# A change to a kernel

A Trainium2 kernel in raw Bass. Each change is traced through the code before it is run; then its result is given, and at the end why.

## The inputs

From the reference program:

~~~python
kernel_name = 'mk_recurrent_d1_jaxref_r8_0bddac'
_drawn_inputs = setup_inputs
def setup_inputs(seed: int=0):
    np.random.seed(seed)
    _w = jnp.asarray
    def _L0_attn_setup():
        import jax, jax.numpy as jnp
        import numpy as np
        DIM = 256
        HEADS = 32
        WINDOW = 8
        B = 4
        N = 197
        def _local_mask(w, n):
            i = jnp.arange(n)[:, None]
            j = jnp.arange(n)[None, :]
            d = jnp.abs(i - j).astype(jnp.float32)
            in_win = (j >= i - w) & (j < i + w)
            return jnp.where(in_win, (w - d / 2.0) / w, 0.0)
        key = jax.random.key(seed)
        k1, k2, k3, k4 = jax.random.split(key, 4)
        x = jax.random.normal(k1, (B, N, DIM), dtype=jnp.float32)
        qkv_w = jax.random.normal(k2, (3 * DIM, DIM), dtype=jnp.float32) * 0.02
        proj_w = jax.random.normal(k3, (DIM, DIM), dtype=jnp.float32) * 0.02
        proj_b = jax.random.normal(k4, (DIM,), dtype=jnp.float32) * 0.02
        return {'x': x, 'qkv_w': qkv_w, 'proj_w': proj_w, 'proj_b': proj_b}
    _L0_attn_in = _L0_attn_setup()
    def _L0_ffn_setup():
        import jax, jax.numpy as jnp
        import numpy as np
        SEQ, BS, D, F, E = (128, 2, 256, 256, 8)
        key = jax.random.key(seed)
        ks = jax.random.split(key, 8)
        s = 0.02
        return {'hidden_states': jax.random.normal(ks[0], (SEQ, BS, D), jnp.float32), 'router_w': jax.random.normal(ks[1], (D, E), jnp.float32) * s, 'gate_w': jax.random.normal(ks[2], (E, D, F), jnp.float32) * s, 'up_w': jax.random.normal(ks[3], (E, D, F), jnp.float32) * s, 'down_w': jax.random.normal(ks[4], (E, F, D), jnp.float32) * s, 'shared_gate_w': jax.random.normal(ks[5], (D, F), jnp.float32) * s, 'shared_up_w': jax.random.normal(ks[6], (D, F), jnp.float32) * s, 'shared_down_w': jax.random.normal(ks[7], (F, D), jnp.float32) * s}
    _L0_ffn_in = _L0_ffn_setup()
    _d = {'L0_attn_x': _L0_attn_in['x'], 'L0_attn_qkv_w': _L0_attn_in['qkv_w'], 'L0_attn_proj_w': _L0_attn_in['proj_w'], 'L0_attn_proj_b': _L0_attn_in['proj_b'], 'L0_ffn_router_w': _L0_ffn_in['router_w'], 'L0_ffn_gate_w': _L0_ffn_in['gate_w'], 'L0_ffn_up_w': _L0_ffn_in['up_w'], 'L0_ffn_down_w': _L0_ffn_in['down_w'], 'L0_ffn_shared_gate_w': _L0_ffn_in['shared_gate_w'], 'L0_ffn_shared_up_w': _L0_ffn_in['shared_up_w'], 'L0_ffn_shared_down_w': _L0_ffn_in['shared_down_w']}
    _x0 = _d['L0_attn_x']
    _d['L0_attn_x'] = jax.random.normal(jax.random.fold_in(jax.random.key(seed), 1), (8, 512, 256), dtype=_x0.dtype)
    del _x0
    return _d
def setup_inputs(seed=0):
    import zlib
    import numpy as np
    out = dict(_drawn_inputs(seed))
    spreads = {}
    factors = {'L0_attn_qkv_w': 8.0,
     'L0_attn_proj_w': 8.0,
     'L0_attn_proj_b': 8.0,
     'L0_ffn_router_w': 8.0,
     'L0_ffn_gate_w': 8.0,
     'L0_ffn_up_w': 8.0,
     'L0_ffn_down_w': 8.0,
     'L0_ffn_shared_gate_w': 8.0,
     'L0_ffn_shared_up_w': 8.0,
     'L0_ffn_shared_down_w': 8.0}
    for name, (base, spread) in spreads.items():
        noise = np.random.default_rng([zlib.crc32(name.encode()), seed]).standard_normal(out[name].shape)
        drawn = base * np.exp(spread * noise) if base else spread * noise
        out[name] = jnp.asarray(drawn.astype(out[name].dtype))
    for name, factor in factors.items():
        out[name] = (out[name] * factor).astype(out[name].dtype)
    return out
~~~

## The kernel

This version passes the check below. Parts that the changes do not touch are left out, as marked.

~~~python
from contextlib import ExitStack
import numpy as np
import concourse.bass as bass
from concourse import mybir
F32 = mybir.dt.float32
BF16 = mybir.dt.bfloat16
I32 = mybir.dt.int32
U32 = mybir.dt.uint32
ALU = mybir.AluOpType
ACT = mybir.ActivationFunctionType
AX = mybir.AxisListType.X
P = 128
BATCH, SEQ, C = 8, 512, 256
H, HD = 32, 8
WIN = 8
NTOK = BATCH * SEQ
T = NTOK // P
KC = C // P
E, F = 8, 256
NT = T + E - 1
NX = NT
EPS = 1e-5
NEG = -3e38
QB = 32
KW = QB + 2 * WIN - 1
KP = 64
HS = 4
G = H // HS
U = NTOK // (2 * QB)
UB = SEQ // (2 * QB)
HALF = 256
KH = HALF + 2 * WIN
NH = NTOK // HALF
UH = HALF // (2 * QB)
PADW = WIN + SEQ + 24
VC = HS * HD
VQ = C // HS
VW = VC + 1
VE = C + E
BW = G * KW
GROUPS = ((0, 4), (4, 12), (12, 20), (20, 28), (28, 32))
BT = SEQ // P
LN = ((0, BT), (BT, T))
SENDS = 4
ROUTE = BATCH
SENT = ROUTE + 2
SPS = 5
E0 = SENT + 8
NP = (NT + 1) // 2
EARLY = 4
MB = 4
CT = 2
NC = T // CT
LAST = U + 2
C_STEP = E0 + NP + 2
C_ID = 0
C_M = C_ID + P
C_BIAS = C_M + KW
C_HEAD = C_BIAS + C
C_STAY = C_HEAD + HS
C_TRI, C_ONE = C_STAY, C_STAY + P
C_FIRST = C_ONE + P
C_TILE = C_FIRST + E
C_MASK = C_TILE + NT
C_END = C_MASK + 6 * KW
def constants(bias):
# ... lines 67 to 78 left out
    key = np.arange(KW)[None, :]
    kinds = (band & (key >= WIN), band, band, band, band, band & (key < QB + WIN))
    c[:, C_MASK:] = np.concatenate([np.where(k, 0.0, NEG) for k in kinds], 1)
    return c
def block_of(n, i):
    return n // 2 * 4 + n % 2 + 2 * i
def mask_kind(n):
    return 0 if n % UB == 0 else 2 if n % UB == UB - 1 else 1
def first_key(n):
    return n // UB * PADW + block_of(n, 0) % (SEQ // QB) * QB
def pair_at(n, lag):
    p = n - E0 - lag
    return [i for i in (2 * p, 2 * p + 1) if 0 <= i < NX]
def jobs_of(n):
    if n == -1:
        return [("tp", 0), ("tp", 1), ("q", 0), ("k0", 0), ("k1", 0)]
    found = []
    h = n // UH + 1
    if h < NH and n % UH == 0:
        found += [("q", h), ("k0", h)]
    if h < NH and n % UH == 1:
        found.append(("k1", h))
    if 1 <= n < BATCH:
        found += [("tp", 2 * n), ("tp", 2 * n + 1)]
    if n == ROUTE:
        found.append(("cnt", 0))
    found += [("xc", i) for i in pair_at(n, 2)]
    found += [("xb", i) for i in pair_at(n, 1)]
    found += [("xa", i) for i in pair_at(n, 0)[:1]]
    if n < U and n % UB < 6:
        found.append((("sg", "su", "sg", "su", "sd", "sd")[n % UB], n))
    found += [("xa", i) for i in pair_at(n, 0)[1:]]
    if n < BATCH:
        found += [("v", t) for t in range(n * BT, n * BT + BT)]
    if n >= 4 and n % 2 == 0 and (n - 4) // 2 < T:
        found.append(("pr", (n - 4) // 2))
    return found
def silu_at(n):
    return [c for c in range(NC) if max(C_STEP + 1 + c, 2 * BT * (c // 2) + 5 + c % 2) == n]
def result_at(n):
    return [c for c in range(NC) if max(C_STEP + 2 + c, 4 * c + 6) == n]
ORDER = [job for n in range(-1, LAST + 1) for job in jobs_of(n)]
JOB = {job: k for k, job in enumerate(ORDER)}
def build(nc, x, wqkv_d, wproj_d, router_w, gate_w, up_w, down_w, sgate_w, sup_w, sdown_w,
          const, out, v_dram, xs_dram, ys_dram):
    ctx = ExitStack()
    with ctx:
        def sb(name, shape, dt=F32):
            return ctx.enter_context(nc.sbuf_tensor(name, shape, dt))
        def sem(name):
            return ctx.enter_context(nc.semaphore(name))
        X = sb("X", [P, T, C])
        xnT = sb("xnT", [P, BATCH, KC, PADW])
        SH0 = sb("SH0", [P, 4, C])
        qBD = [sb(f"qBD{i}", [P, KC, HALF // QB, HS, QB]) for i in range(2)]
        kBD = [sb(f"kBD{i}", [P, KC, HS, KH]) for i in range(2)]
        Sx = [sb(f"Sx{i}", [P, 2 * G, KP]) for i in range(3)]
        PTs = [sb(f"PTs{i}", [P, 2, KC, 2, P]) for i in range(2)]
        vS = [sb(f"vS{i}", [P, BT, VE]) for i in range(2)]
        VB = [sb(f"VB{i}", [P, 2, 2, HS, 2 * VW]) for i in range(2)]
        O = sb("O", [P, KC, 2, HS, HD])
        OT = [sb(f"OT{i}", [P, KC * 2, 2, QB]) for i in range(2)]
        mx = [sb(f"mx{i}", [P, 2 * G]) for i in range(3)]
        rs = [sb(f"rs{i}", [P, KC, 2, HS]) for i in range(2)]
        wqkv = sb("wqkv", [P, KC, 3 * C + E])
        wp = sb("wp", [P, KC, C])
        wsgu = sb("wsgu", [P, KC, 2 * F])
        wsdn = sb("wsdn", [P, KC, C])
        tg = sb("tg", [P, SEQ])
        ag = sb("ag", [P, SEQ])
        hTs = sb("hTs", [P, KC, SEQ])
        EB = sb("EB", [P, 2 * KC * 2 * F + 2 * KC * C])
        S0 = sb("S0", [P, EARLY, C])
        blank = sb("blank", [P, C])
        egu = EB[:, 0:2 * KC * 2 * F].rearrange("p (b k f) -> p b k f", b=2, k=KC)
        edn = EB[:, 2 * KC * 2 * F:].rearrange("p (b k c) -> p b k c", b=2, k=KC)
        stage = sb("stage", [P, 4, C])
        xT = sb("xT", [P, 2, KC, P])
        et = sb("et", [P, F])
        ea = sb("ea", [P, 2, F])
        ehT = sb("ehT", [P, 2, KC, P])
        yb = sb("yb", [P, 3, C])
        cst = sb("cst", [P, C_STAY])
        identb = sb("identb", [P, P], BF16)
        maskb = sb("maskb", [P, 6, HS, KW], BF16)
        slot = sb("slot", [P, T], U32)
        cnt = sb("cnt", [P, 5, E])
# ... lines 166 to 177 left out
        Y = [EB[:, i * CT * C:(i + 1) * CT * C] for i in range(3)]
        XR = [EB[:, (3 + i) * CT * C:(4 + i) * CT * C] for i in range(3)]
        ident = cst[:, C_ID:C_ID + P]
        mw = cst[:, C_M:C_M + KW]
        bias = cst[:, C_BIAS:C_BIAS + C]
        tri = rcst[:, C_TRI - C_STAY:C_TRI - C_STAY + P]
        ones = rcst[:, C_ONE - C_STAY:C_ONE - C_STAY + P]
        maskf = rcst[:, C_MASK - C_STAY:].rearrange("p (m k) -> p m k", m=6)
        psS = ctx.enter_context(nc.psum_tensor("psS", [P, 2, 512], F32))
        psV = ctx.enter_context(nc.psum_tensor("psV", [P, KC, 512], F32))
        psM = [ctx.enter_context(nc.psum_tensor(f"psM{i}", [P, 512], F32)) for i in range(MB)]
        def shared_rows(t):
            b, k = divmod(t, SEQ // P)
            rows = SH0 if b == 0 else xnT[:, b - 1].rearrange("p k c -> p (k c)")[:, 0:4 * C].rearrange("p (t c) -> p t c", c=C)
            return rows[:, k:k + CT, :]
        s_x = [sem(f"s_x{i}") for i in range(len(GROUPS))]
        s_const, s_wq, s_ws, s_wr, s_fill, s_zero, s_cast, s_one, s_pad = (
            sem("s_" + n) for n in ("const", "wq", "ws", "wr", "fill", "zero", "cast", "one", "pad"))
        s_dve, s_bn, s_var, s_sqrt = (sem("s_" + n) for n in ("dve", "bn", "var", "sqrt"))
        n_xn, n_xT, n_lgc = (sem("n_" + n) for n in ("xn", "xT", "lgc"))
        r_sc, r_tanh, r_sce, r_oh, r_cnt, r_slot, r_row, r_tab = (
            sem("r_" + n) for n in ("sc", "tanh", "sce", "oh", "cnt", "slot", "row", "tab"))
        r_scat = [sem(f"r_scat{i}") for i in range(SENDS)]
        m_full = [sem(f"m_full{i}") for i in range(MB)]
        a_qk, a_S, a_mul, a_max, a_sub, a_exp, a_PT, a_V, a_PV, a_rec, a_nrm, a_OT, a_s = (
            sem("a_" + n) for n in ("qk", "S", "mul", "max", "sub", "exp", "PT", "V", "PV", "rec", "nrm", "OT", "s"))
        x_v, x_vd = ([sem(f"x_{n}{i}") for i in range(2)] for n in ("v", "vd"))
        f_tg, f_ag, f_hT, f_sh = (sem("f_" + n) for n in ("tg", "ag", "hT", "sh"))
        b_in, b_wd, b_st = ([sem(f"b_{n}{i}") for i in range(k)] for n, k in (("in", 4), ("wd", 2), ("st", 3)))
        b_wg = [sem(f"b_wg{i}") for i in range(2)]
        b_xT, b_et, b_ea, b_hT, b_y = (sem("b_" + n) for n in ("xT", "et", "ea", "hT", "y"))
        d_y, d_x, d_st = ([sem(f"d_{n}{i}") for i in range(3)] for n in ("y", "x", "st"))
        d_z, d_t, d_w, d_g, d_o = (sem("d_" + n) for n in ("z", "t", "w", "g", "o"))
        x_tiles = x.rearrange("(t p) c -> p t c", p=P)
        out_v = out.rearrange("(t p) c -> p t c", p=P)
        def attended(t):
            return S0[:, t:t + 1, :] if t < EARLY else X[:, t:t + 1, :]
        def full(eng, job):
            eng.wait_ge(m_full[JOB[job] % MB], JOB[job] // MB + 1)
            return psM[JOB[job] % MB]
        def freed(eng, job):
            kind, i = job
            if kind in ("q", "k0", "k1"):
                eng.wait_ge(a_qk, 3 * i + ("q", "k0", "k1").index(kind) + 1)
            elif kind == "cnt":
                eng.wait_ge(r_cnt, 1)
            elif kind == "tp":
# ... lines 225 to 227 left out
            elif kind == "v":
                eng.wait_ge(a_V, i + 1)
            elif kind == "xb":
                eng.wait_ge(b_hT, i + 1)
# ... lines 232 to 239 left out
            else:
                eng.wait_ge(a_s, i + 1)
        block = ctx.enter_context(nc.Block())
        @block.sync
        def _(sp):
# ... lines 245 to 256 left out
            for lo, hi in ((0, WIN), (WIN + SEQ, PADW)):
                sp.dma_start(v_rows[lo:hi], blank[0:hi - lo, :].unsqueeze(1).broadcast_to([hi - lo, BATCH, C])).then_inc(s_pad, 16)
            sp.wait_ge(s_zero, 2)
            sp.wait_ge(s_one, 1)
            def fill(i):
                n_r = min(4, NT - 4 * i)
                sp.dma_start(xs_dram[i * 4 * P:(i * 4 + n_r) * P, :].rearrange("(p r) c -> p r c", r=n_r),
                             blank[:, :].unsqueeze(1).broadcast_to([P, n_r, C])).then_inc(s_fill, 16)
            def keep_v(b):
                sp.wait_ge(a_V, BT * (b + 1))
                at = b * PADW + WIN
                sp.dma_start(v_dram[at:at + SEQ, :].rearrange("(t p) c -> p t c", p=P), vS[b % 2][:, :, 0:C]).then_inc(x_vd[b % 2], 16)
            def spread_v(n):
                b = n // UB
                sp.wait_ge(x_vd[b % 2], 16 * (b // 2 + 1))
                if n == 0:
                    sp.wait_ge(s_pad, 16 * 2)
                if n >= 2:
                    sp.wait_ge(a_PV, n - 1)
                at = first_key(n)
                for h in range(HS):
                    sp.dma_start(VB[n % 2][QB * h:QB * h + QB, :, :, h, 1:1 + VQ].rearrange("p i k c -> p (i k) c"),
                                 v_dram[at:at + P, h * VQ:(h + 1) * VQ].rearrange("(a p) c -> p a c", p=QB)).then_inc(x_v[n % 2], 16)
            def expert(i):
                return sp.value_load(etabi[0:1, i:i + 1], min_val=0, max_val=E - 1)
            def load_weights(i):
                e = expert(i)
                if i >= 2:
                    full(sp, ("xb", i - 2))
                for w, c0 in ((gate_w, 0), (up_w, F)):
                    sp.dma_start(egu[:, i % 2, :, c0:c0 + F],
                                 w[bass.ds(e, 1)].rearrange("e (k p) f -> p (e k) f", p=P)).then_inc(b_wg[i % 2], 16)
            def load_down(i):
                e = expert(i)
                if i >= 2:
                    full(sp, ("xc", i - 2))
                sp.dma_start(edn[:, i % 2, :, :],
                             down_w[bass.ds(e, 1)].rearrange("e (k p) c -> p (e k) c", p=P)).then_inc(b_wd[i % 2], 16)
            def load_rows(i):
                if i >= 4:
                    full(sp, ("xa", i - 4))
                sp.dma_start(stage[:, i % 4, :], xs_dram[i * P:(i + 1) * P, :]).then_inc(b_in[i % 4], 16)
            def load_x(c):
                b = c % 3
                if c == 0:
                    full(sp, ("xc", NX - 1))
                if c >= 3:
                    sp.wait_ge(d_st[b], 16 * (c // 3))
                sp.dma_start(XR[b].rearrange("p (t c) -> p t c", t=CT), x_tiles[:, c * CT:(c + 1) * CT, :]).then_inc(d_x[b], 16)
            def store(c):
                b = c % 3
                sp.wait_ge(d_o, c + 1)
                sp.dma_start(out_v[:, c * CT:(c + 1) * CT, :], XR[b].rearrange("p (t c) -> p t c", t=CT)).then_inc(d_st[b], 16)
# ... lines 310 to 343 left out
        def _(pool):
# ... lines 345 to 356 left out
            nc.gpsimd.tensor_copy(identb[:, :], ident).then_inc(s_cast, 1)
            nc.gpsimd.tensor_copy(maskb[:, :, :, :], maskf.unsqueeze(2).broadcast_to([P, 6, HS, KW])).then_inc(s_cast, 1)
            def scatter(t):
                pool.wait_ge(r_row, t + 1)
                pool.indirect_dma_start(xs_dram, bass.IndirectOffsetOnAxis(ap=slot[:, t:t + 1], axis=0),
                                        X[:, t, :], None).then_inc(r_scat[t // (T // SENDS)], 16)
            def subtract(n):
                pool.wait_ge(a_max, n + 1)
                s = Sx[n % 3][:, :, 0:KW]
                nc.gpsimd.tensor_tensor(s, s, mx[n % 3][:, :].unsqueeze(2).broadcast_to([P, 2 * G, KW]),
                                        ALU.subtract).then_inc(a_sub, 1)
            def gather(c):
                b = c % 3
                if c == 0:
                    for k in range(3):
                        pool.wait_ge(b_st[k], 16 * len(range(k, NX, 3)))
                if c >= 3:
                    pool.wait_ge(d_w, c - 2)
                for k in range(CT):
                    t = c * CT + k
                    pool.indirect_dma_start(Y[b][:, k * C:(k + 1) * C], None, ys_dram,
                                            bass.IndirectOffsetOnAxis(ap=slot[:, t:t + 1], axis=0)).then_inc(d_y[b], 16)
            def combine(c):
                b = c % 3
                z = shared_rows(c * CT).rearrange("p t c -> p (t c)")
                pool.wait_ge(d_y[b], 16 * CT * (c // 3 + 1))
                pool.wait_ge(f_sh, c + 1)
                nc.gpsimd.tensor_tensor(z, Y[b], z, ALU.add).then_inc(d_z, 1)
# ... lines 385 to 402 left out
        def _(act):
            def copy(dst, src):
                return nc.scalar.activation(dst, src, ACT.Copy)
            def rows_of(k):
                ps = full(act, ("tp", k))
                if k == 0:
                    act.wait_ge(s_zero, 1)
                b, t = divmod(2 * k, BT)
                at = WIN + t * P
                copy(xnT[:, b, :, at:at + 2 * P], ps[:, :].rearrange("p (k c) -> p k c", k=KC)).then_inc(n_xT, 1)
            def qk_out(kind, h):
                ps = full(act, (kind, h))
                if h == 0:
                    act.wait_ge(s_zero, 2)
                if h >= 2:
                    act.wait_ge(a_S, UH * (h - 1))
                if kind == "q":
                    q = ps[:, :].rearrange("p (k b q) -> p k b q", k=KC, q=QB)
                    for i in range(HS):
                        last = nc.scalar.activation(qBD[h % 2][:, :, :, i, :], q, ACT.Copy, scale=cst[:, C_HEAD + i:C_HEAD + i + 1])
                else:
                    j = int(kind[1])
                    for i in range(HS):
                        rows = slice(32 * i, 32 * i + 32)
                        last = copy(kBD[h % 2][rows, j, i, :], ps[rows, 0:KH])
                last.then_inc(a_qk, 1)
            def exps(n):
                act.wait_ge(a_sub, n + 1)
                s = Sx[n % 3][:, :, 0:KW]
                nc.scalar.activation(s, s, ACT.Exp).then_inc(a_exp, 1)
            def v_out(t):
                ps, b = full(act, ("v", t)), t // BT
                if b >= 2:
                    act.wait_ge(x_vd[b % 2], 16 * (b // 2))
                    act.wait_ge(n_lgc, b - 1)
                copy(vS[b % 2][:, t % BT, :], ps[:, 0:VE]).then_inc(a_V, 1)
            def shared(kind, n):
                k, b = n % UB, n // UB
                ps = full(act, (kind, n))
                if kind == "sg":
                    g = 2 * b + k // 2
                    if g >= 1:
                        act.wait_ge(f_ag, g)
                    nc.scalar.activation(tg[:, :], ps[:, :], ACT.Tanh, scale=0.5).then_inc(f_tg, 1)
                if kind == "sd":
                    copy(shared_rows(b * 4 + (k - 4) * 2), ps[:, :].rearrange("p (t c) -> p t c", c=C)).then_inc(f_sh, 1)
            def x_out(i):
                ps = full(act, ("xa", i))
                if i >= 2:
                    full(act, ("xb", i - 2))
                copy(xT[:, i % 2, :, :], ps[:, 0:C].rearrange("p (k c) -> p k c", k=KC)).then_inc(b_xT, 1)
            def gate_out(i):
                ps = full(act, ("xb", i))
                if i >= 1:
                    act.wait_ge(b_ea, i)
                nc.scalar.activation(et[:, :], ps[:, 0:F], ACT.Tanh, scale=0.5).then_inc(b_et, 1)
            def y_out(i):
                ps = full(act, ("xc", i))
                if i >= 3:
                    act.wait_ge(b_st[i % 3], 16 * (i // 3))
                copy(yb[:, i % 3, :], ps[:, 0:C]).then_inc(b_y, 1)
                act.wait_ge(b_y, i + 1)
                act.dma_start(ys_dram[i * P:(i + 1) * P, :], yb[:, i % 3, :]).then_inc(b_st[i % 3], 16)
            def silu(c):
                act.wait_ge(d_z, c + 1)
                z = shared_rows(c * CT).rearrange("p t c -> p (t c)")
                nc.scalar.activation(Y[c % 3], z, ACT.Tanh, scale=0.5).then_inc(d_t, 1)
            def deviation(i):
                lo, hi = LN[i]
                act.wait_ge(s_var, i + 1)
                nc.scalar.activation(mv[:, 2, lo:hi], mv[:, 1, lo:hi], ACT.Sqrt).then_inc(s_sqrt, 1)
            deviation(0)
# ... lines 475 to 479 left out
            def score():
                act.wait_ge(r_sc, 1)
                nc.scalar.activation(mv[:, 5, :], mv[:, 4, :], ACT.Tanh, scale=0.5).then_inc(r_tanh, 1)
            def scale(t):
                if t == 0:
                    act.wait_ge(r_sce, 1)
                nc.scalar.activation(X[:, t, :], X[:, t, :], ACT.Copy, scale=mv[:, 7, t:t + 1]).then_inc(r_row, 1)
            for n in range(LAST + 1):
                if 1 <= n <= U:
                    exps(n - 1)
                for c in silu_at(n):
                    silu(c)
                for job in jobs_of(n):
                    if job[0] in ("q", "k0", "k1"):
                        qk_out(*job)
                    if job[0] == "tp":
                        rows_of(job[1])
                if n == ROUTE:
                    score()
                for t in range((n - SENT) * SPS, min((n - SENT + 1) * SPS, T)):
                    if t >= 0:
                        scale(t)
                for i in pair_at(n, 2)[:1]:
                    y_out(i)
                for i in pair_at(n, 2)[1:]:
                    y_out(i)
                for i in pair_at(n, 1):
                    gate_out(i)
                for i in pair_at(n, 0)[:1]:
                    x_out(i)
                for job in jobs_of(n):
                    if job[0] in ("sg", "sd"):
                        shared(*job)
                for i in pair_at(n, 0)[1:]:
                    x_out(i)
                for job in jobs_of(n):
                    if job[0] == "v":
                        v_out(job[1])
        @block.vector
        def _(dve):
            tt, ts, stt = nc.vector.tensor_tensor, nc.vector.tensor_scalar, nc.vector.scalar_tensor_tensor
            copy, reduce = nc.vector.tensor_copy, nc.vector.tensor_reduce
            done = [0]
            def step(ins):
                ins.then_inc(s_dve, 1)
                done[0] += 1
                dve.wait_ge(s_dve, done[0])
            def moments(i):
                dve.wait_ge(s_x[i], 16)
                for t in range(*GROUPS[i]):
                    nc.vector.bn_stats(stats[:, t:t + 1, :], X[:, t:t + 1, :]).then_inc(s_bn, 1)
            def variance(i):
                lo = slice(*LN[i])
                dve.wait_ge(s_bn, LN[i][1])
                me, m2e, mo, m2o = (stats[:, lo, k] for k in (1, 2, 4, 5))
                m = lambda k: mv[:, k, lo]
                tt(m(0), me, mo, ALU.add)
                tt(m(3), me, mo, ALU.subtract)
                step(tt(m(4), m2e, m2o, ALU.add))
                ts(m(0), m(0), 0.5, None, ALU.mult)
                step(tt(m(3), m(3), m(3), ALU.mult))
                step(ts(m(4), m(4), 1.0 / C, EPS, ALU.mult, ALU.add))
                step(ts(m(3), m(3), 0.25, None, ALU.mult))
                step(tt(m(1), m(3), m(4), ALU.add))
                copy(m(7), m(1)).then_inc(s_var, 1)
            def deviation(i):
                m = lambda k: mv[:, k, slice(*LN[i])]
                dve.wait_ge(s_sqrt, i + 1)
                step(nc.vector.reciprocal(m(3), m(2)))
                step(tt(m(3), m(3), m(1), ALU.mult))
                step(tt(m(3), m(3), m(2), ALU.add))
                step(ts(m(3), m(3), 0.5, None, ALU.mult))
                step(nc.vector.reciprocal(m(6), m(3)))
            def normalise(b):
                for t in range(b * BT, b * BT + BT):
                    ins = ts(X[:, t, :], X[:, t, :], mv[:, 0, t:t + 1], mv[:, 6, t:t + 1], ALU.subtract, ALU.mult)
                    if t % 2:
                        ins.then_inc(n_xn, 1)
            def logits(b):
                dve.wait_ge(a_V, BT * (b + 1))
                copy(lg[:, b * BT:(b + 1) * BT, :], vS[b % 2][:, :, C:VE]).then_inc(n_lgc, 1)
            v3 = lambda k: rt[:, k, :].rearrange("p (t e) -> p t e", e=E)
            def choose():
                dve.wait_ge(n_lgc, BATCH)
                step(reduce(mv[:, 4, :], lg[:, :, :], AX, ALU.max))
                copy(mv[:, 7, :], mv[:, 4, :]).then_inc(r_sc, 1)
                step(tt(v3(0), lg[:, :, :], mv[:, 4, :].unsqueeze(2).broadcast_to([P, T, E]), ALU.is_ge))
                first = rcst[:, C_FIRST - C_STAY:C_FIRST - C_STAY + E].unsqueeze(1).broadcast_to([P, T, E])
                step(tt(v3(0), v3(0), first, ALU.mult))
                step(reduce(mv[:, 3, :], v3(0), AX, ALU.max))
                tt(v3(1), first, mv[:, 3, :].unsqueeze(2).broadcast_to([P, T, E]), ALU.is_equal).then_inc(r_oh, 1)
            def score():
                dve.wait_ge(r_tanh, 1)
                ts(mv[:, 7, :], mv[:, 5, :], 0.5, 0.5, ALU.mult, ALU.add).then_inc(r_sce, 1)
            def rank():
                ps = full(dve, ("cnt", 0))
                copy(rt[:, 0, :], ps[:, 0:T * E])
                copy(rt[:, 2, :], ps[:, T * E:2 * T * E]).then_inc(r_cnt, 1)
                dve.wait_ge(r_cnt, 1)
                for e in range(E):
                    ins = nc.vector.tensor_tensor_scan(v3(3)[:, :, e], ones[:, 0:T], v3(2)[:, :, e], 0.0, ALU.mult, ALU.add)
                step(ins)
            def tiles_of():
                step(copy(cnt[:, 0, :], v3(3)[:, T - 1, :]))
                step(ts(cnt[:, 1, :], cnt[:, 0, :], float(P - 1), None, ALU.add))
                step(copy(cnti[:, :], cnt[:, 1, :]))
                step(ts(cnti[:, :], cnti[:, :], 7, None, ALU.arith_shift_right))
                step(copy(cnt[:, 2, :], cnti[:, :]))
                step(nc.vector.tensor_tensor_scan(cnt[:, 3, :], ones[:, 0:E], cnt[:, 2, :], 0.0, ALU.mult, ALU.add))
                step(tt(cnt[:, 4, :], cnt[:, 3, :], cnt[:, 2, :], ALU.subtract))
                step(ts(cnt[:, 4, :], cnt[:, 4, :], float(P), None, ALU.mult))
            def slots():
                step(tt(rt[:, 3, :], rt[:, 3, :], rt[:, 2, :], ALU.subtract))
                step(tt(rt[:, 3, :], rt[:, 3, :], rt[:, 0, :], ALU.add))
                step(tt(v3(3), v3(3), cnt[:, 4, :].unsqueeze(1).broadcast_to([P, T, E]), ALU.add))
                step(tt(rt[:, 3, :], rt[:, 3, :], rt[:, 1, :], ALU.mult))
                step(reduce(mv[:, 3, :], v3(3), AX, ALU.add))
                copy(slot[:, :], mv[:, 3, :]).then_inc(r_slot, 1)
            def table():
                step(tt(etab[:, :, :], rcst[:, C_TILE - C_STAY:C_TILE - C_STAY + NT].unsqueeze(2).broadcast_to([P, NT, E]),
                        cnt[:, 3, :].unsqueeze(1).broadcast_to([P, NT, E]), ALU.is_ge))
                step(reduce(etabs[:, :], etab[:, :, :], AX, ALU.add))
                step(ts(etabs[:, :], etabs[:, :], float(E - 1), None, ALU.min))
                copy(etabi[:, :], etabs[:, :]).then_inc(r_tab, 1)
            def weigh(n):
                dve.wait_ge(a_S, n + 1)
                if n == 0:
                    dve.wait_ge(s_zero, 2)
                if n >= 3:
                    dve.wait_ge(a_PT, n - 2)
                s = Sx[n % 3][:, :, :].rearrange("p (j g) k -> p j g k", j=KC)[:, :, :, 0:KW]
                tt(s, psS[:, :, 0:BW].rearrange("p j (g k) -> p j g k", k=KW),
                   mw.unsqueeze(1).unsqueeze(1).broadcast_to([P, 2, G, KW]), ALU.mult).then_inc(a_mul, 1)
            def largest(n):
                dve.wait_ge(a_mul, n + 1)
                if n >= 3:
                    dve.wait_ge(a_sub, n - 2)
                reduce(mx[n % 3][:, :], Sx[n % 3][:, :, 0:KW], AX, ALU.max).then_inc(a_max, 1)
            def gate(i):
                ps = full(dve, ("xb", i))
                dve.wait_ge(b_et, i + 1)
                if i >= 2:
                    dve.wait_ge(b_hT, i - 1)
                stt(ea[:, i % 2, :], et[:, :], 1.0, ps[:, 0:F], ALU.add, ALU.mult).then_inc(b_ea, 1)
            def gated(i):
                ps = full(dve, ("xb", i))
                if i >= 2:
                    full(dve, ("xc", i - 2))
                dve.wait_ge(b_ea, i + 1)
                stt(ehT[:, i % 2, :, :].rearrange("p k t -> p (k t)"), ea[:, i % 2, :], 0.5, ps[:, F:2 * F],
                    ALU.mult, ALU.mult).then_inc(b_hT, 1)
            def flipped(n):
                dve.wait_ge(a_exp, n + 1)
                if n >= 2:
                    dve.wait_ge(a_PV, n - 1)
                for k in range(2):
                    last = nc.vector.transpose(PTs[n % 2][:, k, :, :, :].rearrange("p j i (r q) -> p (j i r) q", q=QB),
                                               Sx[n % 3][:, :, k * QB:(k + 1) * QB])
                last.then_inc(a_PT, 1)
            def divide(n):
                dve.wait_ge(a_PV, n + 1)
                for j in range(KC):
                    sums = psV[:, j, j:j + 2 * HS * VW].rearrange("p (i c) -> p i c", c=VW)[:, :, VC * j]
                    ins = nc.vector.reciprocal(rs[n % 2][:, j, :, :].rearrange("p i s -> p (i s)"), sums)
                ins.then_inc(a_rec, 1)
                dve.wait_ge(a_rec, n + 1)
                if n >= 1:
                    dve.wait_ge(a_OT, n)
                v = psV[:, :, 1:1 + 2 * HS * VW].rearrange("p j (i c) -> p j i c", c=VW)
                inverse = rs[n % 2][:, :, :, :].rearrange("p j i s -> p j (i s)")
                o = O[:, :, :, :, :].rearrange("p j i s d -> p j (i s) d")
                for h in range(HS):
                    rows = slice(QB * h, QB * h + QB)
                    last = tt(o[rows], v[rows, :, :, HD * h:HD * h + HD],
                              inverse[rows].unsqueeze(3).broadcast_to([QB, KC, 8, HD]), ALU.mult)
                last.then_inc(a_nrm, 1)
            def turned(n):
                t = n // 2
                if t >= 2 and n % 2 == 0:
                    full(dve, ("pr", t - 2))
                dve.wait_ge(a_nrm, n + 1)
                nc.vector.transpose(OT[t % 2][:, :, n % 2, :], O[:, :, :, :, :].rearrange("p j i s d -> p (j i) (s d)")).then_inc(a_OT, 1)
            def shared(kind, n):
                b, c = n // UB, n % UB // 2
                ps = full(dve, (kind, n))
                if kind == "sg":
                    dve.wait_ge(f_tg, 2 * b + c + 1)
                    stt(ag[:, :], tg[:, :], 1.0, ps[:, :], ALU.add, ALU.mult).then_inc(f_ag, 1)
                else:
                    dve.wait_ge(f_ag, 2 * b + c + 1)
                    if b >= 1 and c == 0:
                        full(dve, ("sd", (b - 1) * UB + 5))
                    stt(hTs[:, c, :], ag[:, :], 0.5, ps[:, :], ALU.mult, ALU.mult).then_inc(f_hT, 1)
            def attention(t):
                ps = full(dve, ("pr", t))
                if t >= EARLY:
                    dve.wait_ge(r_scat[t // (T // SENDS)], 16 * (T // SENDS))
                tt(attended(t), ps[:, 0:C].unsqueeze(1), bias.unsqueeze(1), ALU.add).then_inc(a_s, 1)
            def silu(c):
                b = c % 3
                z = shared_rows(c * CT).rearrange("p t c -> p (t c)")
                dve.wait_ge(d_t, c + 1)
                stt(z, Y[b], 1.0, z, ALU.add, ALU.mult).then_inc(d_w, 1)
            def result(c):
                b, t = c % 3, CT * c
                s = (S0[:, t:t + CT, :] if t < EARLY else X[:, t:t + CT, :]).rearrange("p t c -> p (t c)")
                dve.wait_ge(a_s, CT * c + CT)
                dve.wait_ge(d_w, c + 1)
                stt(s, shared_rows(t).rearrange("p t c -> p (t c)"), 0.5, s, ALU.mult, ALU.mult).then_inc(d_g, 1)
                dve.wait_ge(d_x[b], 16 * (c // 3 + 1))
                dve.wait_ge(d_g, c + 1)
                tt(XR[b], s, XR[b], ALU.add).then_inc(d_o, 1)
            moments(0)
            variance(0)
# ... lines 694 to 698 left out
            for v in VB:
                for h in range(HS):
                    for c in (0, 2 * VW - 1):
                        ins = nc.vector.memset(v[QB * h:QB * h + QB, :, :, h, c:c + 1], 1.0)
            ins.then_inc(s_one, 1)
            for n in range(LAST + 1):
                if n < U:
                    weigh(n)
                    largest(n)
                if n == 0:
                    variance(1)
                    deviation(1)
                if n + 1 < BATCH:
                    normalise(n + 1)
                if n == ROUTE:
                    rank()
                    tiles_of()
                if n == ROUTE + 1:
                    score()
                    slots()
                if n == ROUTE + 2:
                    table()
                if 0 <= n - 1 < U:
                    flipped(n - 1)
                for i in pair_at(n, 1)[:1]:
                    gate(i)
                    gated(i)
                if 0 <= n - 2 < U:
                    divide(n - 2)
                    turned(n - 2)
                for i in pair_at(n, 1)[1:]:
                    gate(i)
                    gated(i)
                for job in jobs_of(n):
                    if job[0] in ("sg", "su"):
                        shared(*job)
                for c in silu_at(n):
                    silu(c)
                if n < BATCH:
                    logits(n)
                for job in jobs_of(n):
                    if job[0] == "pr":
                        attention(job[1])
                if n == ROUTE - 1:
                    choose()
                for c in result_at(n):
                    result(c)
        @block.tensor
        def _(pe):
            mm, flip = nc.tensor.matmul, nc.tensor.transpose
            def bank(job):
                if JOB[job] >= MB:
                    freed(pe, ORDER[JOB[job] - MB])
                return psM[JOB[job] % MB]
            def posted(last, job):
                last.then_inc(m_full[JOB[job] % MB], 1)
            def rows(k):
                ps = bank(("tp", k))
                pe.wait_ge(n_xn, k + 1)
                for kc in range(KC):
                    for i in range(2):
                        last = flip(ps[:, (2 * kc + i) * P:(2 * kc + i + 1) * P], X[:, 2 * k + i, kc * P:(kc + 1) * P], ident)
                posted(last, ("tp", k))
            def project(kind, h):
                ps = bank((kind, h))
                b, at = h // 2, h % 2 * HALF
                pe.wait_ge(n_xT, 2 * b + 2)
                if kind == "q":
                    for j in range(KC):
# ... lines 768 to 776 left out
            def scores(n):
                h, u = divmod(n, UH)
                if n == 0:
                    pe.wait_ge(s_cast, 2)
                if n >= 1:
                    pe.wait_ge(a_mul, n)
                if u == 0:
                    pe.wait_ge(a_qk, 3 * h + 3)
                kind = 2 * mask_kind(n)
                for j in range(KC):
                    mm(psS[:, j, 0:BW], identb[:, :], maskb[:, kind:kind + 2, :, :].rearrange("p i r k -> p (i r k)"),
                       start=True, stop=False)
                    for i in range(2):
                        k = block_of(n, i) % (HALF // QB)
                        last = mm(psS[:, j, i * HS * KW:(i + 1) * HS * KW], qBD[h % 2][:, j, k, :, :].rearrange("p s q -> p (s q)"),
                                  kBD[h % 2][:, j, :, k * QB:k * QB + KW], start=False, stop=i == 1)
                last.then_inc(a_S, 1)
            def values(t):
                ps, b = bank(("v", t)), t // BT
                at = WIN + t % BT * P
                pe.wait_ge(n_xT, 2 * b + 2)
                if t == 0:
                    pe.wait_ge(s_wr, 16)
                for kc in range(KC):
                    last = mm(ps[:, 0:VE], xnT[:, b, kc, at:at + P], wqkv[:, kc, 2 * C:3 * C + E], start=kc == 0, stop=kc == KC - 1)
                posted(last, ("v", t))
            def weighted(n):
                pe.wait_ge(a_PT, n + 1)
                pe.wait_ge(x_v[n % 2], 16 * HS * (n // 2 + 1))
                if n == 0:
                    pe.wait_ge(s_one, 1)
                if n >= 1:
                    pe.wait_ge(a_nrm, n)
                for j in range(KC):
                    for i in range(2):
                        at = j + i * HS * VW
                        for k in range(2):
                            last = mm(psV[:, j, at:at + HS * VW], PTs[n % 2][:, k, j, i, :],
                                      VB[n % 2][:, i, k, :, VW * j:VW * j + VW], start=k == 0, stop=k == 1)
                last.then_inc(a_PV, 1)
            def output(t):
                ps = bank(("pr", t))
                pe.wait_ge(a_OT, 2 * t + 2)
                for j in range(KC):
                    last = mm(ps[:, 0:C], OT[t % 2][:, 2 * j:2 * j + 2, :, :].rearrange("p i a q -> p (i a q)"), wp[:, j, :],
                              start=j == 0, stop=j == KC - 1)
                posted(last, ("pr", t))
            def shared(kind, n):
                b, k = divmod(n, UB)
                ps = bank((kind, n))
                if n == 0:
                    pe.wait_ge(s_ws, 16 * 4)
                if kind == "sd":
                    pe.wait_ge(f_hT, 2 * b + 2)
                    for i in range(2):
                        at = ((k - 4) * 2 + i) * P
                        for fc in range(KC):
                            last = mm(ps[:, i * C:(i + 1) * C], hTs[:, fc, at:at + P], wsdn[:, fc, :],
                                      start=fc == 0, stop=fc == KC - 1)
                else:
                    at = k // 2 * P + (F if kind == "su" else 0)
                    for kc in range(KC):
                        last = mm(ps[:, :], wsgu[:, kc, at:at + P], xnT[:, b, kc, WIN:WIN + SEQ],
                                  start=kc == 0, stop=kc == KC - 1)
                posted(last, (kind, n))
            def counts():
                ps = bank(("cnt", 0))
                pe.wait_ge(r_oh, 1)
                mm(ps[:, 0:T * E], tri, rt[:, 1, :], start=True, stop=True)
                posted(mm(ps[:, T * E:2 * T * E], ones, rt[:, 1, :], start=True, stop=True), ("cnt", 0))
            def expert_rows(i):
                ps = bank(("xa", i))
                pe.wait_ge(b_in[i % 4], 16 * (i // 4 + 1))
                for kc in range(KC):
                    last = flip(ps[:, kc * P:(kc + 1) * P], stage[:, i % 4, kc * P:(kc + 1) * P], ident)
                posted(last, ("xa", i))
            def expert_up(i):
                ps = bank(("xb", i))
                pe.wait_ge(b_xT, i + 1)
                pe.wait_ge(b_wg[i % 2], 32 * (i // 2 + 1))
                for f in range(2 * F // P):
                    for kc in range(KC):
                        last = mm(ps[:, f * P:(f + 1) * P], egu[:, i % 2, kc, f * P:(f + 1) * P], xT[:, i % 2, kc, :],
                                  start=kc == 0, stop=kc == KC - 1)
                posted(last, ("xb", i))
            def expert_down(i):
                ps = bank(("xc", i))
                pe.wait_ge(b_hT, i + 1)
                pe.wait_ge(b_wd[i % 2], 16 * (i // 2 + 1))
                for fc in range(KC):
                    last = mm(ps[:, 0:C], ehT[:, i % 2, fc, :], edn[:, i % 2, fc, :], start=fc == 0, stop=fc == KC - 1)
                posted(last, ("xc", i))
            pe.wait_ge(s_const, 16 * 2)
            rows(0)
            rows(1)
            pe.wait_ge(s_wq, 16)
            for kind in ("q", "k0", "k1"):
                project(kind, 0)
# ... lines 875 to 906 left out
_INS = ["L0_attn_x", "L0_attn_qkv_w", "L0_attn_proj_w", "L0_ffn_router_w", "L0_ffn_gate_w",
        "L0_ffn_up_w", "L0_ffn_down_w", "L0_ffn_shared_gate_w", "L0_ffn_shared_up_w", "L0_ffn_shared_down_w"]
def laid_out(name, a):
    if name == "L0_attn_x":
        return a.reshape(BATCH * SEQ, C)
    if name == "L0_attn_qkv_w":
        w = a.T
        values = w[:, 2 * C:].reshape(C, KC, HS, HS, HD).transpose(0, 3, 1, 2, 4).reshape(C, C)
        return np.concatenate([w[:, 0:2 * C], values], 1)
    if name == "L0_attn_proj_w":
        return a.T.reshape(KC, P, C).transpose(1, 0, 2)
    return a
def kernel(**inputs):
# ... lines 920 to 924 left out
    for name in _INS:
        a = _np.ascontiguousarray(laid_out(name, _np.asarray(inputs[name])))
        arrays["in_" + name] = a
        args.append(nc.dram_tensor("in_" + name, a.shape, F32, kind="ExternalInput").ap())
    arrays["const"] = constants(_np.asarray(inputs["L0_attn_proj_b"]))
    args.append(nc.dram_tensor("const", (P, C_END), F32, kind="ExternalInput").ap())
    args.append(nc.dram_tensor("out_0", (BATCH * SEQ, C), F32, kind="ExternalOutput").ap())
    for name, shape in (("v_dram", (BATCH * PADW, C)), ("xs_dram", (NT * P, C)), ("ys_dram", (NT * P, C))):
        args.append(nc.dram_tensor(name, shape, F32, kind="Internal").ap())
# ... lines 934 to 937 left out
~~~

## The check

Each version is built for the chip and then run in the instruction-level simulator with its race detector on. The run must end, and the outputs must be finite and agree with the reference within bounds. A version can fail by a data race, a semaphore race, a deadlock, NaN or inf, wrong values, a read of memory that it has not written, or a refusal by the build. The simulator fills memory that was never written with NaN and refuses most reads of bytes that still belong to an earlier tile.

## Change 1, to the kernel above

~~~diff
--- before.py
+++ after.py
@@ -136,6 +136,7 @@
         PTs = [sb(f"PTs{i}", [P, 2, KC, 2, P]) for i in range(2)]
         vS = [sb(f"vS{i}", [P, BT, VE]) for i in range(2)]
         VB = [sb(f"VB{i}", [P, 2, 2, HS, 2 * VW]) for i in range(2)]
+        Or = sb("Or", [P, KC, 2, HS, HD])
         O = sb("O", [P, KC, 2, HS, HD])
         OT = [sb(f"OT{i}", [P, KC * 2, 2, QB]) for i in range(2)]
         mx = [sb(f"mx{i}", [P, 2 * G]) for i in range(3)]
@@ -199,8 +200,8 @@
             sem("r_" + n) for n in ("sc", "tanh", "sce", "oh", "cnt", "slot", "row", "tab"))
         r_scat = [sem(f"r_scat{i}") for i in range(SENDS)]
         m_full = [sem(f"m_full{i}") for i in range(MB)]
-        a_qk, a_S, a_mul, a_max, a_sub, a_exp, a_PT, a_V, a_PV, a_rec, a_nrm, a_OT, a_s = (
-            sem("a_" + n) for n in ("qk", "S", "mul", "max", "sub", "exp", "PT", "V", "PV", "rec", "nrm", "OT", "s"))
+        a_qk, a_S, a_mul, a_max, a_sub, a_exp, a_PT, a_V, a_PV, a_O, a_rec, a_nrm, a_OT, a_s = (
+            sem("a_" + n) for n in ("qk", "S", "mul", "max", "sub", "exp", "PT", "V", "PV", "O", "rec", "nrm", "OT", "s"))
         x_v, x_vd = ([sem(f"x_{n}{i}") for i in range(2)] for n in ("v", "vd"))
         f_tg, f_ag, f_hT, f_sh = (sem("f_" + n) for n in ("tg", "ag", "hT", "sh"))
         b_in, b_wd, b_st = ([sem(f"b_{n}{i}") for i in range(k)] for n, k in (("in", 4), ("wd", 2), ("st", 3)))
@@ -430,6 +431,16 @@
                 act.wait_ge(a_sub, n + 1)
                 s = Sx[n % 3][:, :, 0:KW]
                 nc.scalar.activation(s, s, ACT.Exp).then_inc(a_exp, 1)
+            def o_out(n):
+                act.wait_ge(a_rec, n + 1)
+                if n >= 1:
+                    act.wait_ge(a_nrm, n)
+                v = psV[:, :, 1:1 + 2 * HS * VW].rearrange("p j (i c) -> p j i c", c=VW)
+                o = Or[:, :, :, :, :].rearrange("p j i s d -> p j (i s) d")
+                for h in range(HS):
+                    rows = slice(QB * h, QB * h + QB)
+                    last = copy(o[rows], v[rows, :, :, HD * h:HD * h + HD])
+                last.then_inc(a_O, 1)
             def v_out(t):
                 ps, b = full(act, ("v", t)), t // BT
                 if b >= 2:
@@ -503,7 +514,11 @@
                     y_out(i)
                 for i in pair_at(n, 2)[1:]:
                     y_out(i)
-                for i in pair_at(n, 1):
+                for i in pair_at(n, 1)[:1]:
+                    gate_out(i)
+                if 0 <= n - 2 < U:
+                    o_out(n - 2)
+                for i in pair_at(n, 1)[1:]:
                     gate_out(i)
                 for i in pair_at(n, 0)[:1]:
                     x_out(i)
@@ -636,23 +651,20 @@
                     last = nc.vector.transpose(PTs[n % 2][:, k, :, :, :].rearrange("p j i (r q) -> p (j i r) q", q=QB),
                                                Sx[n % 3][:, :, k * QB:(k + 1) * QB])
                 last.then_inc(a_PT, 1)
-            def divide(n):
+            def invert(n):
                 dve.wait_ge(a_PV, n + 1)
                 for j in range(KC):
                     sums = psV[:, j, j:j + 2 * HS * VW].rearrange("p (i c) -> p i c", c=VW)[:, :, VC * j]
                     ins = nc.vector.reciprocal(rs[n % 2][:, j, :, :].rearrange("p i s -> p (i s)"), sums)
                 ins.then_inc(a_rec, 1)
+            def divide(n):
                 dve.wait_ge(a_rec, n + 1)
+                dve.wait_ge(a_O, n + 1)
                 if n >= 1:
                     dve.wait_ge(a_OT, n)
-                v = psV[:, :, 1:1 + 2 * HS * VW].rearrange("p j (i c) -> p j i c", c=VW)
-                inverse = rs[n % 2][:, :, :, :].rearrange("p j i s -> p j (i s)")
-                o = O[:, :, :, :, :].rearrange("p j i s d -> p j (i s) d")
-                for h in range(HS):
-                    rows = slice(QB * h, QB * h + QB)
-                    last = tt(o[rows], v[rows, :, :, HD * h:HD * h + HD],
-                              inverse[rows].unsqueeze(3).broadcast_to([QB, KC, 8, HD]), ALU.mult)
-                last.then_inc(a_nrm, 1)
+                inverse = rs[n % 2][:, :, :, :].rearrange("p j i s -> p (j i s)").unsqueeze(2).broadcast_to([P, 2 * G, HD])
+                tt(O[:, :, :, :, :].rearrange("p j i s d -> p (j i s) d"), Or[:, :, :, :, :].rearrange("p j i s d -> p (j i s) d"),
+                   inverse, ALU.mult).then_inc(a_nrm, 1)
             def turned(n):
                 t = n // 2
                 if t >= 2 and n % 2 == 0:
@@ -724,14 +736,16 @@
                     gate(i)
                     gated(i)
                 if 0 <= n - 2 < U:
-                    divide(n - 2)
-                    turned(n - 2)
+                    invert(n - 2)
                 for i in pair_at(n, 1)[1:]:
                     gate(i)
                     gated(i)
                 for job in jobs_of(n):
                     if job[0] in ("sg", "su"):
                         shared(*job)
+                if 0 <= n - 2 < U:
+                    divide(n - 2)
+                    turned(n - 2)
                 for c in silu_at(n):
                     silu(c)
                 if n < BATCH:
@@ -806,7 +820,7 @@
                 if n == 0:
                     pe.wait_ge(s_one, 1)
                 if n >= 1:
-                    pe.wait_ge(a_nrm, n)
+                    pe.wait_ge(a_O, n)
                 for j in range(KC):
                     for i in range(2):
                         at = j + i * HS * VW
~~~

### Trace

1. The hunks in order.
- New SBUF tensor `Or` [P, KC, 2, HS, HD]: 2·2·4·8 = 128 fp32, 512 bytes per partition.
- New semaphore `a_O`.
- New ScalarE `o_out(n)`: waits `a_rec`, `a_nrm`; four copies `psV` to `Or`; increments `a_O`.
- ScalarE loop: `o_out(n - 2)` placed between the two `gate_out` calls.
- VectorE `divide` split: `invert` (reciprocals into `rs`), and `divide` (one multiply `Or`·`rs` into `O`, waits `a_rec`, `a_O`, `a_OT`).
- VectorE loop: `invert(n - 2)` at the old place; `divide` and `turned` moved after `shared`.
- TensorE `weighted(n)` waits `a_O >= n` in place of `a_nrm >= n`.

2. Counts. U = 4096/64 = 64, LAST = 66. `invert`, `o_out`, `divide` each run for n = 0..63 at steps 2..65, one increment each. `a_O` is incremented only by the last copy of `o_out`; `divide(63)` waits 64, `weighted(63)` waits 63. Both are reachable. One producer engine, so a value k means k calls finished; the Trainium skill, "PSUM — Partial Sum Buffer", states that the ScalarE and VectorE queues are strict FIFO and that an increment attached to an instruction fires on its completion.

3. PSUM `psV`, two banks. That page warns that two engines on one bank and quadrant collide even when both read. Can ScalarE's copy overlap VectorE's reciprocal? `o_out(n)` starts with `act.wait_ge(a_rec, n + 1)`, so `invert(n)` is complete. `invert(n+1)` waits `a_PV >= n+2`, from `weighted(n+1)`, which waits `a_O >= n+1`. The chain per n: matmuls, reciprocals, copies, next matmuls. With n = 0: a_PV 1, a_rec 1, a_O 1, then `weighted(1)`. With n = 63: a_PV 64, a_rec 64, a_O 64.

4. Is TensorE's write of `psV` behind every reader? The readers are now `invert` and `o_out`; `divide` no longer names `psV`. `a_O >= n` follows `o_out(n-1)`, which followed `a_rec >= n`. Both readers of round n-1 are covered by `pe.wait_ge(a_O, n)`. And `o_out(n)` reads after `weighted(n)` through `a_rec`, since `invert` opens with `dve.wait_ge(a_PV, n + 1)`.

5. `Or`. Written by `o_out(n)`: rows 32h..32h+31 for h = 0..3, shape [32, 2, 8, 8] each, which fills all 128 partitions × 128 elements before `divide(0)` passes `a_O >= 1`. The four copies write disjoint partitions. Overwrite by `o_out(n)` against the read in `divide(n-1)`: `act.wait_ge(a_nrm, n)` closes it, `a_nrm` being on the multiply. For n = 31 the wait is 31, given by `divide(30)`.

6. Bytes read from `psV`: the view `v` is the old one. Columns 1..264 of each bank, split into 8 groups of 33, sub-columns 8h..8h+7 ≤ 31, highest column 1+231+31 = 263. Bank 0 is written 0..263, bank 1 is written 1..264 (`at = j + i*132`). All read columns are written.

7. `rs` and `O`. `invert(n)` writes `rs[n % 2]`, last read by `divide(n-2)` on the same engine. `invert(n)` waits `a_PV >= n+1` ← `weighted(n)` waits `a_O >= n` ← `o_out(n-1)` waits `a_nrm >= n-1` ← `divide(n-2)` complete. For n = 2: a_PV 3, a_O 2, a_nrm 1. The chain closes it. The read of `rs` in `divide(n)` keeps `dve.wait_ge(a_rec, n + 1)`. The write of `O` keeps `a_OT >= n`; `turned(n)` keeps `a_nrm >= n+1`.

8. Values. `(j i s)` merges to 2·2·4 = 16 = 2·G (G = 8) in `O`, `Or` and `rs`, all contiguous, HD = 8 broadcast. Element (p, j, i, s, d) is `v[p, j, i·4+s, 8h+d]·rs[p, j, i, s]`, equal to the old product. Operands: ScalarE reads fp32 PSUM from partitions 0/32/64/96 with three free dims and writes SBUF at the same partitions; the skill's table gives ScalarE PSUM read access. The multiply has two SBUF inputs, both starting at partition 0, so the different-quadrant hang of the Trainium skill, "VectorE: DVE Perf Modes", is not met.

9. Did `a_nrm` or the old position guard anything else on TensorE? `PTs` and `VB` are guarded by `a_PT`, `x_v`, `a_PV`, unchanged. `OT` writes keep `full(dve, ("pr", t-2))`; `output(t)` keeps `a_OT >= 2t+2`.

10. Deadlock. The TensorE main loop (lines 875 to 906) and part of `freed` are left out, so the place of `weighted` among the jobs is not printed. Step n on VectorE: gate/gated(first), invert(n-2), gate/gated(second), shared, divide(n-2), turned(n-2). On ScalarE: y_out ×2, gate_out(first), o_out(n-2), gate_out(second), x_out, shared.
- `o_out(n-2)` needs `invert(n-2)`, preceded by gate(first), whose `b_et` comes from gate_out(first), ahead of `o_out`. It needs `divide(n-3)` of step n-1, which needed `o_out(n-3)` and VectorE `shared` of step n-1, fed by ScalarE's step n-1.
- gate(second) needs gate_out(second), after `o_out(n-2)`, which needs only earlier VectorE work. No cycle between these two engines.

11. Through TensorE. ScalarE work after `o_out(n-2)` now depends on `weighted(n-2)`; ScalarE work before it (qk_out, rows_of, y_out, gate_out(first)) now precedes `weighted(n-1)`. Could `weighted(n-2)` wait on a bank that ScalarE frees later in step n? ScalarE jobs after `o_out` are xb(second), xa, sg/sd, v. In the old code VectorE ran `divide(n-2)` before gate(second) and `shared`, so TensorE could not have `weighted(n-2)` behind a bank freed by those. Banks of xa(first), sd and v of step n are freed by ScalarE: `weighted(n-2)` would be blocked only if it stood four jobs after one of them. Its placement is unseen.

12. The later `turned(n-2)`: job ("pr", (n-4)/2) of step n needs `a_OT >= n-2`, from `turned(n-3)` at step n-1, and is last in `jobs_of(n)`. For n = 4: `a_OT >= 2`, `turned(1)` at step 3. It now follows `shared` of step 3, whose job precedes ("pr", 0) in ORDER. `weighted(n-1)` needs `o_out(n-2)`, which needs jobs cnt-side up to xb(first) of step n and `divide(n-3)`; the old wait `a_nrm >= n-1` already stood behind gated(first) of step n, hence xb(first), and y_out's xc jobs precede xb in ORDER. y_out's `b_st` wait is on its own DMA three tiles back. No new cycle appears in printed lines.

13. Space: 512 bytes more per partition; several allocations are left out, so the total cannot be formed.

14. Weighing. Every new access to `psV`, `Or`, `rs` and `O` has an ordering line, and the product is unchanged. The riskiest new access is ScalarE's read of `psV` between VectorE's read and TensorE's next write, closed by `act.wait_ge(a_rec, n + 1)` and `pe.wait_ge(a_O, n)`. Remaining risk lies in the unprinted TensorE loop order (a hang) and in SBUF space. The version is expected to pass.

Verdict before the run: it passes the check (chance of passing: 77 in 100).

### Result

The version passed the check. It also gave the right result on a Trainium2 chip.

## Why change 1 passed

A near version failed with a data race:

~~~text
PsumBankConflict: PSUM bank conflict (core 0): Activation READ(psV) and the earlier DVE READ(psV) both use PSUM bank 2, partitions 0-31, and nothing orders them: the earlier instruction is DVE instruction #107 and engine Activation is only synchronized with DVE instructions through #97.
Prior Instruction I-3932 : DVE Reciprocal wait:S[a_PV]>=1 out=[dt.float32@rs0_set:[[16, 128], [1, 8]]] in=[dt.float32@psV_set:[[1024, 128], [33, 8]]] 
Current Instruction I-2337 : ACT Activation wait:S[a_PV]>=1 out=[dt.float32@Or_set:[[128, 32], [1, 128]]] in=[dt.float32@psV_set+1:[[1024, 32], [512, 2], [33, 8], [1, 8]], 0, 1, 0] func=ActivationFunctionType.Copy 
~~~

From that version to this one:

~~~diff
--- before.py
+++ after.py
@@ -433,5 +433,5 @@
                 nc.scalar.activation(s, s, ACT.Exp).then_inc(a_exp, 1)
             def o_out(n):
-                act.wait_ge(a_PV, n + 1)
+                act.wait_ge(a_rec, n + 1)
                 if n >= 1:
                     act.wait_ge(a_nrm, n)
@@ -652,5 +652,5 @@
                                                Sx[n % 3][:, :, k * QB:(k + 1) * QB])
                 last.then_inc(a_PT, 1)
-            def divide(n):
+            def invert(n):
                 dve.wait_ge(a_PV, n + 1)
                 for j in range(KC):
@@ -658,4 +658,5 @@
                     ins = nc.vector.reciprocal(rs[n % 2][:, j, :, :].rearrange("p i s -> p (i s)"), sums)
                 ins.then_inc(a_rec, 1)
+            def divide(n):
                 dve.wait_ge(a_rec, n + 1)
                 dve.wait_ge(a_O, n + 1)
@@ -736,6 +737,5 @@
                     gated(i)
                 if 0 <= n - 2 < U:
-                    divide(n - 2)
-                    turned(n - 2)
+                    invert(n - 2)
                 for i in pair_at(n, 1)[1:]:
                     gate(i)
@@ -744,4 +744,7 @@
                     if job[0] in ("sg", "su"):
                         shared(*job)
+                if 0 <= n - 2 < U:
+                    divide(n - 2)
+                    turned(n - 2)
                 for c in silu_at(n):
                     silu(c)
@@ -819,5 +822,4 @@
                 if n >= 1:
                     pe.wait_ge(a_O, n)
-                    pe.wait_ge(a_rec, n)
                 for j in range(KC):
                     for i in range(2):
~~~

The change adds a third engine on the two banks of `psV`: ScalarE's copies in `o_out` read them beside VectorE's reciprocals in `invert` and TensorE's writes in `weighted`. The Trainium skill, "PSUM — Partial Sum Buffer", states the deciding rule: two engines on one bank and quadrant collide, a ScalarE read with a VectorE read included.

The line that holds it is `act.wait_ge(a_rec, n + 1)`. It puts the copies after the reciprocals, which wait for `a_PV >= n + 1`. `pe.wait_ge(a_O, n)` then holds the next matmuls until the copies finish. The three users form one chain per round.

The near version had `act.wait_ge(a_PV, n + 1)` there. Both readers were released by the same increment and nothing ordered them against each other. The message shows this: I-3932 (DVE Reciprocal) and I-2337 (ACT Copy) both wait on `S[a_PV]>=1` and read bank 2, partitions 0-31. The reciprocal reads columns 0, 33, 66 and so on, and the copy reads columns 1 to 8 of each group of 33. The bytes are disjoint and the bank is shared. Message and skill page agree. By that page a chip raises `PSUM_COLLISION` where the two reads overlap in time, and colliding reads mostly return wrong data; no chip run of the near version is shown.

The trace in hindsight. Step 3 decided it: it found the read-against-read hazard on `psV` and closed it with `act.wait_ge(a_rec, n + 1)`, the line the near version lacked. Step 4 closed the write side with `pe.wait_ge(a_O, n)`.

Steps 10 to 12 rested on the left-out TensorE main loop and part of `freed`; step 11 left the place of `weighted` open. Step 13 could not form the SBUF total. The pass settles both doubts: the run ended, and the 512 added bytes per partition fit.

To carry over. When a PSUM evacuation is moved to a second engine while another engine still reads the same bank and quadrant, check that the two readers are ordered against each other, not merely both behind the matmul's semaphore, even where their columns differ. Then check that the next matmul waits on the last reader of that chain.
